# A change to a kernel

A Trainium2 kernel in raw Bass. Each change is traced through the code before it is run; then its result is given, and at the end why.

## The inputs

From the reference program:

~~~python
kernel_name = 'mk_gnn_ffn_d1_gnn_r8_944a0f'
~~~

The reference program's inputs, by name, type and shape:

~~~text
x: float32 [1250, 512]
src: int32 [40000]
dst: int32 [40000]
L0_gnn_W1: float32 [512, 256]
L0_gnn_b1: float32 [256]
L0_gnn_W2: float32 [256, 512]
L0_gnn_b2: float32 [512]
L0_ffn_W_gate: float32 [512, 8]
L0_ffn_b_gate: float32 [8]
L0_ffn_W_thr: float32 [512, 1]
L0_ffn_b_thr: float32 [1]
L0_ffn_W_exp: float32 [8, 512, 512]
L0_ffn_b_exp: float32 [8, 512]
~~~

## The kernel

This version passes the check below. Parts that the changes do not touch are left out, as marked.

~~~python
from contextlib import ExitStack
import concourse.bass as bass
from concourse import mybir
ALU = mybir.AluOpType
ACT = mybir.ActivationFunctionType
AX_X = mybir.AxisListType.X
F32 = mybir.dt.float32
F16 = mybir.dt.float16
I32 = mybir.dt.int32
I16 = mybir.dt.int16
ds = bass.ds
LN_EPS = 1e-5
MAX_THRESHOLD = 0.25
WSCALE = 64.0
def gnn_moe(nc, x, src, dst, W1, b1, W2, b2, Wg, bg, Wt, bt, We, be, out):
    N, D = x.shape
    C = W1.shape[1]
    NE = src.shape[0]
    EXP = We.shape[0]
    TILES = 10
    R = N // TILES
    KD = D // 128
    KC = C // 128
    EP = 125
# ... lines 25 to 28 left out
    HI = 5
    LO = 250
    SW = HI * LO
    WPT = 5
    NW = TILES * WPT
    PART = 4
# ... lines 35 to 41 left out
    SEG = 128
    SEGS = 3
    REC = 2 * SEGS
    HOT = SEGS * SEG
# ... lines 46 to 48 left out
    BANK = 512
# ... lines 50 to 53 left out
    with ExitStack() as ctx:
        def sb(name, shape, dt=F32):
            return ctx.enter_context(nc.sbuf_tensor(name, shape, dt))
        def sem(name):
            return ctx.enter_context(nc.semaphore(name))
        ps_g = ctx.enter_context(nc.psum_tensor("ps_g", [128, 5 * BANK], F32))
        ps_w = [ctx.enter_context(nc.psum_tensor(f"ps_w{i}", [128, BANK], F32)) for i in range(2)]
        ps_a = ctx.enter_context(nc.psum_tensor("ps_a", [128, BANK], F32))
        g_view = ps_g[:, 0:KC * SW].rearrange("p (c s) -> p c s", c=KC)
        RING = 4
        ps_exp = [ps_g[0:R, i * BANK:(i + 1) * BANK] for i in range(RING)]
        ps_gate = ps_g[0:R, RING * BANK:RING * BANK + TILES * 2 * G1].rearrange("p (t g) -> p t g", t=TILES)
        ps_t = [ps_a, ps_w[1]]
        ps_y = [ps_w[0][0:R, :]] + ps_exp
        YS = len(ps_y)
# ... lines 69 to 81 stand in the diff
        step_inv = sb("step_inv", [NW, 1])
        first_end = sb("first_end", [NW, 1])
        step_half = sb("step_half", [NW, 1])
# ... lines 85 to 89 left out
        x_sb = sb("x_sb", [R, TILES, D])
        w1_sb = sb("w1_sb", [128, KD, C])
        b1_all = sb("b1_all", [R, C])
        std_diag = [sb(f"std_diag{i}", [R, R]) for i in range(2)]
        w2_sb = sb("w2_sb", [128, KC, D])
        b2_sb = sb("b2_sb", [R, D])
# ... lines 96 to 103 stand in the diff
        early = sb("early", [128, KC * SW])
        hi_a, hi_f, lo_f, pos_f = (early[0:ROWS, k * EP * GJ:(k + 1) * EP * GJ].rearrange("p (j e) -> p j e", j=GJ)
# ... lines 106 to 121 left out
        HOTS = 8
        split = sb("split", [128, HOTS * PART * HOT], F16)
        hot = [split[0:EP, b * PART * HOT:(b + 1) * PART * HOT].rearrange("p (c h) -> p c h", c=PART) for b in range(HOTS)]
        stats1 = sb("stats1", [R, TILES, 6])
        mv1 = sb("mv1", [R, TILES, 2])
        std1 = sb("std1", [R, TILES])
# ... lines 128 to 143 stand in the diff
        rstd2 = sb("rstd2", [R, TILES])
        shift2 = sb("shift2", [R, TILES])
# ... lines 146 to 151 stand in the diff
        lg_c = sb("lg_c", [R, TILES, EXP])
        ex = sb("ex", [R, TILES, EXP])
        ex_sum = sb("ex_sum", [R, TILES])
        ex_rec = sb("ex_rec", [R, TILES])
        te = sb("te", [R, TILES])
# ... lines 157 to 164 left out
        weight = sb("weight", [R, TILES, EXP])
        weight_s = sb("weight_s", [R, EXP, TILES])
# ... lines 167 to 170 left out
        wg_in, bg_in, be_in = sem("wg_in"), sem("bg_in"), sem("be_in")
        we_in = [sem(f"we_in{i}") for i in range(2)]
# ... lines 173 to 182 left out
        r_done, r_ready = sem("r_done"), sem("r_ready")
# ... lines 184 to 187 left out
        win_done, win_out = sem("win_done"), sem("win_out")
        win_moved = [sem(f"win_moved{q}") for q in range(WPT)]
        a_summed = sem("a_summed")
        g_done = sem("g_done")
        we_hi_done, we_lo_done = sem("we_hi_done"), sem("we_lo_done")
        wg_hi_done, wg_lo_done = sem("wg_hi_done"), sem("wg_lo_done")
        deg_done, deg_ready = sem("deg_done"), sem("deg_ready")
        g_out, y_done, xb_ready, x1_ready = sem("g_out"), sem("y_done"), sem("xb_ready"), sem("x1_ready")
        ln2_stats, ln2_mv, ln2_std, ln2_rstd = sem("ln2_stats"), sem("ln2_mv"), sem("ln2_std"), sem("ln2_rstd")
        ln2_shift = sem("ln2_shift")
        xn2_ready, xn2_turned, xhi_ready, xlo_ready = sem("xn2_ready"), sem("xn2_turned"), sem("xhi_ready"), sem("xlo_ready")
        gate_done, gate_step, exps_ready = sem("gate_done"), sem("gate_step"), sem("exps_ready")
        logits_ready = sem("logits_ready")
# ... lines 201 to 206 stand in the diff
        NORM_AT = {0: 2, 1: 4, 2: 5, 3: 6}
        STD_AT = {0: 0, 2: 1, 3: 2, 4: 3, 5: 4}
        RSTD_AT = {1: 0, 3: 1, 4: 2, 5: 3, 6: 4}
        LAST_SLOT = {2: 0, 4: 1, 5: 2, 6: 3, 7: 4, 8: 5, 9: 6}
        turn_bank = [ps_g[:, (3 + k) * BANK:(4 + k) * BANK] for k in range(2)]
# ... lines 212 to 217 stand in the diff
        def fixed_of(w):
            return next(n for end, n in FIXED if w < end)
# ... lines 220 to 223 left out
        def freed_by(w):
            return w - 2 if w < EARLY + 2 else w - 3 if w < EARLY + 4 else w - 4
# ... lines 226 to 237 stand in the diff
            sp.dma_start(dst_i[:, :, :], dst.rearrange("(g j e) -> g j e", j=GJ, e=EP)).then_inc(dst_in, 16)
            sp.dma_start(src_i[:, :, :], src.rearrange("(g j e) -> g j e", j=GJ, e=EP)).then_inc(src_in, 16)
            for j in range(TILES // 2):
                if j == 1:
                    sp.dma_start(w1_sb[:, :, :], W1.rearrange("(k p) c -> p k c", p=128)).then_inc(w1_in, 16)
                sp.dma_start(x_sb[0:112, 2 * j:2 * j + 2, :],
                             x[2 * j * R:(2 * j + 2) * R, :].rearrange("(t p) d -> p t d", p=R)[0:112, :, :]).then_inc(x_in[j], 16)
            sp.dma_start(b1_all[:, :], b1.partition_broadcast(R)).then_inc(b1_in, 16)
            def load_expert(e):
                sp.dma_start(stage[e % 2][:, :].rearrange("p (k f) -> p k f", k=KD),
                             We[e, :, :].rearrange("(k p) f -> p k f", p=128)).then_inc(we_in[e % 2], 16)
# ... lines 249 to 253 left out
            sp.dma_start(bg_sb[:, 0:EXP], bg.partition_broadcast(R)).then_inc(bg_in, 16)
            sp.dma_start(bg_sb[:, EXP:G1], bt.partition_broadcast(R)).then_inc(bg_in, 16)
            load_expert(0)
            load_expert(1)
            for w in range(NW):
                i, q = w // WPT, w % WPT
                sp.wait_ge(win_out, w + 1)
                if q == 0 and i >= 3:
                    sp.wait_ge(g_done, i - 2)
# ... lines 263 to 277 stand in the diff
            nc.gpsimd.memset(ident[:, :], 0.0).then_inc(const_base, 1)
            nc.gpsimd.memset(ones[:, :], 1.0).then_inc(const_ready, 1)
# ... lines 280 to 315 left out
            pool.wait_ge(self_base, 2)
            nc.gpsimd.affine_select(out=self_pos[0:WIN, :], in_=self_pos[0:WIN, :], compare_op=ALU.not_equal, fill=1.0,
# ... lines 318 to 323 stand in the diff
                act.dma_start(x_sb[112:R, a:z, :], x.rearrange("(t p) d -> p t d", p=R)[112:R, a:z, :]).then_inc(x_rest[k], 16)
            act.wait_ge(const_ready, 2)
            nc.scalar.activation(std1[:, 0:1], eps[0:R, :], ACT.Sqrt).then_inc(ln1_warm, 1)
            act.wait_ge(lo_ready, 5)
            def low_places(q):
                nc.scalar.activation(places[q][:, :, SEG:HOT], iota_lo[:, :].unsqueeze(1).broadcast_to([EP, PART, 2 * SEG]),
                                     ACT.Copy).then_inc(lo_ready, 1)
            def positions(w):
                nc.scalar.activation(places[w % WPT][:, :, 0:SEG], iota_pos[:, :, :], ACT.Identity,
                                     bias=win_base[:, w:w + 1], scale=1.0).then_inc(pos_ready, 1)
            def deviations(j):
                act.wait_ge(ln1_mv, 2 * j + 2)
                nc.scalar.activation(std1[:, 2 * j:2 * j + 2], mv1[:, 2 * j:2 * j + 2, 1], ACT.Sqrt, bias=eps[0:R, :],
                                     scale=1.0).then_inc(ln1_std, 1)
# ... lines 338 to 383 left out
            for k in range(SLOTS):
# ... lines 385 to 389 left out
                if k + XTS < TILES:
                    turned(k + XTS)
                if k in LAST_SLOT:
                    block_out(LAST_SLOT[k])
            rectified(TILES - 1)
            for w in range(max(LAST_SLOT.values()) + 1, NW):
# ... lines 396 to 405 stand in the diff
            def deviation(i):
                act.wait_ge(ln2_mv, i + 1)
                nc.scalar.activation(std2[:, i:i + 1], mv2[:, i, 1:2], ACT.Sqrt, bias=eps[0:R, :], scale=1.0).then_inc(ln2_std, 1)
            def norm(i):
                act.wait_ge(ln2_shift, i + 1)
                if i >= 2:
                    act.wait_ge(xn2_turned, i - 1)
                nc.scalar.activation(xn[i % 2][:, :], x_sb[:, i, :], ACT.Identity, bias=shift2[:, i:i + 1],
# ... lines 414 to 443 stand in the diff
            nc.vector.tensor_reduce(cmin[:, :], dst_i[:, :, :], AX_X, ALU.min).then_inc(prep, 1)
            nc.vector.tensor_reduce(cmax[:, :], dst_i[:, :, :], AX_X, ALU.max).then_inc(prep, 1)
            dve.wait_ge(const_ready, CONSTS)
            dve.wait_ge(prep, 2)
            nc.vector.tensor_tensor(above[:, :, :], last_row[:, :].unsqueeze(1).broadcast_to([ROWS, GJ, NW]),
                                    cmin[:, :].unsqueeze(2).broadcast_to([ROWS, GJ, NW]), ALU.is_ge).then_inc(prep, 1)
            nc.vector.tensor_tensor(below[:, :, :], base_row[:, :].unsqueeze(1).broadcast_to([ROWS, GJ, NW]),
                                    cmax[:, :].unsqueeze(2).broadcast_to([ROWS, GJ, NW]), ALU.is_le).then_inc(prep, 1)
# ... lines 452 to 559 left out
            def column_sum(i):
# ... lines 561 to 563 left out
                nc.vector.tensor_tensor(a_sum, a_t[0] if i == 1 else a_sum, a_t[i % 3], ALU.add).then_inc(a_summed, 1)
            for w in range(NW):
# ... lines 566 to 568 left out
                if w >= 3 * WPT + 1 and (w - 1) % WPT == 0:
                    column_sum((w - 1) // WPT - 2)
            column_sum(TILES - 2)
# ... lines 572 to 583 stand in the diff
            dve.wait_ge(b2_in, 16)
            dve.wait_ge(bg_in, 32)
            for i in range(TILES):
                nc.vector.scalar_tensor_tensor(out=x_sb[:, i, :], in0=b2_sb[:, :], scalar=deg1[:, i:i + 1], in1=x_sb[:, i, :],
                                               op0=ALU.mult, op1=ALU.add).then_inc(xb_ready, 1)
            def turn_over(i):
                if i < TILES:
                    dve.wait_ge(xb_ready, i + 1)
                    dve.wait_ge(y_done, i + 1)
                    nc.vector.tensor_tensor(x_sb[:, i, :], ps_y[i % YS], x_sb[:, i, :], ALU.add).then_inc(x1_ready, 1)
                if 1 <= i <= TILES:
                    dve.wait_ge(ln2_std, i)
                    nc.vector.reciprocal(rstd2[:, i - 1:i], std2[:, i - 1:i]).then_inc(ln2_rstd, 1)
                if i < TILES:
                    dve.wait_ge(x1_ready, i + 1)
                    nc.vector.bn_stats(stats2[:, i, :], x_sb[:, i, :]).then_inc(ln2_stats, 1)
                if 1 <= i <= TILES:
                    dve.wait_ge(ln2_rstd, i)
                    nc.vector.scalar_tensor_tensor(out=shift2[:, i - 1:i], in0=mv2[:, i - 1, 0:1], scalar=-1.0, in1=rstd2[:, i - 1:i],
                                                   op0=ALU.mult, op1=ALU.mult).then_inc(ln2_shift, 1)
                if i < TILES:
                    dve.wait_ge(ln2_stats, i + 1)
# ... lines 606 to 613 stand in the diff
                s[0] = s[0] + 1
                dve.wait_ge(gate_step, s[0])
            def per_tile(col):
                return col[:, :].unsqueeze(2).broadcast_to([R, TILES, EXP])
            def gate_weights():
# ... lines 619 to 641 left out
                step(nc.vector.scalar_tensor_tensor(out=wnone[:, :], in0=wsum[:, :], scalar=0.0, in1=wsum[:, :],
                                                    op0=ALU.is_equal, op1=ALU.add))
                step(nc.vector.reciprocal(wrec[:, :], wnone[:, :]))
                nc.vector.tensor_tensor(weight[:, :, :], picked[:, :, :], per_tile(wrec), ALU.mult).then_inc(weight_ready, 1)
                dve.wait_ge(weight_ready, 1)
# ... lines 647 to 689 stand in the diff
            pe.wait_ge(hits_ready, 2)
            for a in range(2):
                for j in range(GJ):
                    turned = nc.tensor.transpose(ps_g[0:NW, a * BANK + j * ROWS:a * BANK + (j + 1) * ROWS], hit_idx[:, a, j, :],
                                                 ident[0:ROWS, 0:ROWS])
# ... lines 695 to 763 left out
            def count(w):
# ... lines 765 to 771 left out
                def one_step():
                    turn = pe.snap(turn_reg)
                    for p, n in enumerate(parts_of(w)):
                        pe.wait_ge(hot_ready[p], turn)
                        for c in range(n):
                            mm = nc.tensor.matmul(bank[:, 0:LO], hot[hot_at(w, p)][:, c, 0:SEG], hot[hot_at(w, p)][:, c, SEG:SEG + LO],
# ... lines 778 to 786 left out
            for w in range(NW):
                count(w)
                if w < WPT + LAG:
                    nc.tensor.matmul(ps_w[w % 2][:, 0:2], zeros[0:1, 0:128], zeros[0:1, 0:2], start=False, stop=True,
                                     skip_group_check=True).then_inc(win_done, 1)
# ... lines 792 to 804 left out
            def y_tile(i):
                pe.wait_ge(g_out, 1 + sum(i >= z for a, z in G_PARTS))
                if i >= YS:
                    pe.wait_ge(x1_ready, i - YS + 1)
                elif i >= 1:
                    pe.wait_ge(g_out, len(G_PARTS))
                for c in range(KC):
                    y = nc.tensor.matmul(ps_y[i % YS], g_sb[:, c, tokens[i]], w2_sb[:, c, :], start=(c == 0), stop=(c == KC - 1))
                y.then_inc(y_done, 1)
# ... lines 814 to 820 stand in the diff
                    t = nc.tensor.transpose(ps_t[i % 2][:, k * 128:k * 128 + R], xn[i % 2][:, k * 128:(k + 1) * 128], ident[0:R, 0:R])
                t.then_inc(xn2_turned, 1)
            def gate(i):
                pe.wait_ge(xlo_ready, i + 1)
                if i == 0:
                    pe.wait_ge(wg_lo_done, 1)
                    pe.wait_ge(g_out, len(G_PARTS))
                for k in range(KD):
                    nc.tensor.matmul(ps_gate[:, i, :], xhi[:, k, tokens[i]], wg_2[:, k, :], start=(k == 0), stop=False,
                                     skip_group_check=True)
                for k in range(KD):
# ... lines 832 to 884 stand in the diff
def kernel(**inputs):
    import numpy as _np
# ... lines 887 to 902 left out
~~~

## The check

Each version is built for the chip and then run in the instruction-level simulator with its race detector on. The run must end, and the outputs must be finite and agree with the reference within bounds. A version can fail by a data race, a semaphore race, a deadlock, NaN or inf, wrong values, a read of memory that it has not written, or a refusal by the build. The simulator fills memory that was never written with NaN and refuses most reads of bytes that still belong to an earlier tile. The race detector takes semaphore waits and drains, with what follows from them, as order. Queue order serves between TensorE's matmuls and transposes, except in the row-tile case below; on another engine it does not order a compute instruction's write after an earlier compute instruction's read, whatever the distance. It also counts as data races, when nothing orders them, two engines on one PSUM bank and 32-partition quadrant, reads included; two matmuls from different row tiles of one tiling mode into one bank and quadrant; and two Pool instructions in which different Q7 cores both read or both write the same 16 partitions, the cores being counted from each operand's start partition. A wait on an engine's compute instruction covers its earlier compute instructions. Most reads of SBUF or PSUM bytes last written under another tensor's name are refused, padding included.

## Change 1, to the kernel above

~~~diff
--- before.py
+++ after.py
@@ -69,13 +69,25 @@
         ps_first = ps_exp + [ps_w[0][0:R, :], ps_a[0:R, :], ps_w[1][0:R, :]]
         FIRST_AT = (0, 1, 2, 3, 4, 5, 6, 0, 1, 4)
         FILL_AT = TILES - RING
+        PAIRS = TILES // 2
+        UNITS = PAIRS * (EXP - 1)
+        H = D // 2
+        ps_y4 = [ps_g[:, 4 * BANK:5 * BANK], ps_g[:, 3 * BANK:4 * BANK], ps_a[:, :], ps_w[1][:, :]]
+        ps_x3 = [ps_g[:, 2 * BANK:3 * BANK], ps_g[:, 0:BANK], ps_g[:, BANK:2 * BANK]]
+        Y_AFTER = (1, 4, 6, 7)
+        X_AFTER = (3, 8, 9)
+        ps_spare = ps_w[0]
+        BLOCKS = 7
+        B11, B21, B22, T1, T2, T3, T4 = range(BLOCKS)
+        S1, S2, S3, S4 = range(4)
         ident = sb("ident", [128, 128])
         self_pos = sb("self_pos", [128, SEG + HI - 1], F16)
         self_lo = sb("self_lo", [128, 2 * LO - WIN], F16)
         iota_pos = sb("iota_pos", [EP, PART, SEG], I16)
         iota_lo = sb("iota_lo", [EP, 2 * SEG], I16)
         win_base = sb("win_base", [EP, NW])
-        places = [sb(f"places{q}", [EP, PART, HOT], I16) for q in range(WPT)]
+        places_all = sb("places", [128, WPT * PART * HOT], I16)
+        places = [places_all[0:EP, q * PART * HOT:(q + 1) * PART * HOT].rearrange("p (c h) -> p c h", c=PART) for q in range(WPT)]
         base_row = sb("base_row", [ROWS, NW])
         last_row = sb("last_row", [ROWS, NW])
         step_col = sb("step_col", [NW, 1])
@@ -96,8 +108,11 @@
         wg_sb = sb("wg_sb", [128, KD, G1])
         bg_sb = sb("bg_sb", [R, G1])
         stage = [sb(f"stage{i}", [128, KD * D]) for i in range(2)]
-        we_hi = [sb(f"we_hi{i}", [128, KD * D], F16) for i in range(2)]
-        we_lo = [sb(f"we_lo{i}", [128, KD * D], F16) for i in range(2)]
+        wb_hi = [sb(f"wb_hi{i}", [128, BLOCKS, 2, H], F16) for i in range(2)]
+        wb_lo = [sb(f"wb_lo{i}", [128, BLOCKS, 2, H], F16) for i in range(2)]
+        we_hi = wb_hi[0][:, :, :, :].rearrange("p q k f -> p (q k f)")[:, 0:KD * D]
+        we_lo = wb_lo[0][:, :, :, :].rearrange("p q k f -> p (q k f)")[:, 0:KD * D]
+        t_sum = sb("t_sum", [128, 4, 2, H])
         wg_2 = sb("wg_2", [128, KD, 2 * G1], F16)
         src_i = sb("src_i", [ROWS, GJ, EP], I32)
         dst_i = sb("dst_i", [ROWS, GJ, EP], I32)
@@ -128,16 +143,32 @@
         rstd1 = sb("rstd1", [R, TILES])
         xn = [sb(f"xn{i}", [R, D]) for i in range(2)]
         XTS = 4
-        x_t = [sb(f"x_t{i}", [128, KD, R]) for i in range(XTS)]
-        r_sb = sb("r_sb", [R, TILES, C])
+        x_t_all = sb("x_t", [128, 2 * 4 * 2 * 128])
+        x_t = [x_t_all[:, i * KD * R:(i + 1) * KD * R].rearrange("p (k t) -> p k t", k=KD) for i in range(XTS)]
+        r_all = sb("r_sb", [128, TILES * C])
+        r_sb = r_all[0:R, :].rearrange("p (t c) -> p t c", t=TILES)
         counts = [sb(f"counts{i}", [SEG, LO]) for i in range(WPT)]
-        late = sb("late", [R, 4 * SW])
-        a_t = [late[:, i * SW:(i + 1) * SW] for i in range(3)]
-        a_sum = late[:, 3 * SW:4 * SW]
-        assert EXP * D <= 4 * SW
-        be_sb = late[:, 0:EXP * D].rearrange("p (e f) -> p e f", e=EXP)
+        late = sb("late", [128, 4 * SW])
+        a_t = [late[0:R, i * SW:(i + 1) * SW] for i in range(3)]
+        a_sum = late[0:R, 3 * SW:4 * SW]
+        assert KD * N <= 4 * SW
+        xt = late[:, 0:KD * N].rearrange("p (k n) -> p k n", k=KD)
         deg1 = sb("deg1", [R, TILES])
         g_sb = early[:, :].rearrange("p (c s) -> p c s", c=KC)
+        KB = 3 * EXP
+        be_in3 = early[0:KB, 0:D]
+        be_hi = early[0:KB, D:D + D // 2].bitcast(F16)
+        be_3 = early[:, D + D // 2:2 * D].bitcast(F16)
+        w_t = early[:, 2 * D:2 * D + N // 2].bitcast(F16)
+        w_3 = sb("w_3", [R, TILES, KB])
+        w_hi = sb("w_hi", [R, TILES, EXP], F16)
+        be_mask = sb("be_mask", [KB, 1])
+        W_GROUPS = ((0, 4), (4, 8), (8, TILES))
+        s_hi = places_all[:, 0:PAIRS * 4 * 2 * 128].bitcast(F16).rearrange("p (j c k t) -> p j c k t", j=PAIRS, c=4, k=2)
+        s_lo = r_all[:, 0:PAIRS * 4 * 128].bitcast(F16).rearrange("p (j c k t) -> p j c k t", j=PAIRS, c=4, k=2)
+        S_SLOTS = 3
+        s_sum = [flat.rearrange("p (c k t) -> p c k t", c=4, k=2) for flat in
+                 (x_t_all[:, 0:1024], x_t_all[:, 1024:2048], places_all[:, PAIRS * 1024:PAIRS * 1024 + 2048].bitcast(F32))]
         stats2 = sb("stats2", [R, TILES, 6])
         mv2 = sb("mv2", [R, TILES, 2])
         std2 = sb("std2", [R, TILES])
@@ -146,6 +177,7 @@
         assert 2 * KD * N <= HOTS * PART * HOT
         xhi = split[:, 0:KD * N].rearrange("p (k n) -> p k n", k=KD)
         xlo = split[:, KD * N:2 * KD * N].rearrange("p (k n) -> p k n", k=KD)
+        assert 2 * KD * N + 128 <= HOTS * PART * HOT
         lg_a = sb("lg_a", [R, TILES, G1])
         lg_b = sb("lg_b", [R, TILES, G1])
         lg_max = sb("lg_max", [R, TILES])
@@ -201,6 +233,13 @@
         weight_ready = sem("weight_ready")
         exp_done, acc_step = sem("exp_done"), sem("acc_step")
         bias_added, out_sent = sem("bias_added"), sem("out_sent")
+        xt_ready, s_pads, s_added, s_hi_done, s_lo_done = (sem("xt_ready"), sem("s_pads"), sem("s_added"), sem("s_hi_done"),
+                                                           sem("s_lo_done"))
+        t_added, wb_hi_done, wb_lo_done = sem("t_added"), sem("wb_hi_done"), sem("wb_lo_done")
+        product_done = sem("product_done")
+        mask_ready, be_hi_done, be_ready, bias_zeroed = sem("mask_ready"), sem("be_hi_done"), sem("be_ready"), sem("bias_zeroed")
+        w_hi_done, w_3_ready, w_turned, w_t_ready, bias_done = (sem("w_hi_done"), sem("w_3_ready"), sem("w_turned"),
+                                                                sem("w_t_ready"), sem("bias_done"))
         ln1_warm = sem("ln1_warm")
         CONSTS = 7
         SLOTS = TILES
@@ -212,6 +251,7 @@
         r_bank = [ps_g[0:R, (1 + k) * BANK:(1 + k) * BANK + C] for k in range(2)]
         mean_bank = ps_g[:, 2 * BANK:2 * BANK + C]
         G_PARTS = ((0, 1), (1, 5), (5, TILES))
+        SUMS_AT = {9: 0, 10: 1, 11: 2}
         tokens = [slice(i * R, (i + 1) * R) for i in range(TILES)]
         def parts_of(w):
             return next(parts for end, parts in STEPS if w < end)
@@ -226,12 +266,16 @@
         def moved(eng, tile):
             for q in range(WPT):
                 eng.wait_ge(win_moved[q], 16 * (tile + 1))
-        def expert_loop(eng, first, body, last):
-            first()
-            with eng.Fori(0, EXP // 2 - 1) as ii:
-                body(2 * ii + 1, 1, ii)
-                body(2 * ii + 2, 0, ii)
-            last(EXP - 1, 1)
+        PRODUCT, READ = {}, {}
+        for t in range(UNITS + 1):
+            for name, u in (("P1", t), ("P7", t - 1), ("P2", t), ("P3", t - 1), ("P6", t), ("P4", t - 1), ("P5", t)):
+                if 0 <= u < UNITS:
+                    PRODUCT[name, u] = len(PRODUCT) + 1
+            for name, u in (("P1", t), ("P7", t - 1), ("P3", t - 1), ("P6", t), ("P4", t - 1), ("P5", t)):
+                if 0 <= u < UNITS:
+                    READ[name, u] = TILES + len(READ) + 1
+        def expert_of(u):
+            return 1 + u // PAIRS
         block = ctx.enter_context(nc.Block())
         @block.sync
         def _(sp):
@@ -263,15 +307,18 @@
                     sp.wait_ge(a_summed, max(i - 3, 1))
                 sp.dma_start(a_t[i % 3][q * WIN:(q + 1) * WIN, :].rearrange("p (h l) -> p h l", h=HI),
                              counts[q][0:WIN * HI, :]).then_inc(win_moved[q], 16)
-            sp.wait_ge(g_done, TILES)
-            sp.wait_ge(deg_done, 1)
-            sp.dma_start(be_sb, be.rearrange("e f -> (e f)").partition_broadcast(R).rearrange("p (e f) -> p e f", e=EXP)).then_inc(be_in, 16)
-            for e in range(2, EXP):
-                sp.wait_ge(we_lo_done, e - 1)
+            sp.wait_ge(we_lo_done, 1)
+            load_expert(2)
+            sp.wait_ge(y_done, TILES)
+            for r in range(3):
+                sp.dma_start(be_in3[r * EXP:(r + 1) * EXP, :], be[:, :]).then_inc(be_in, 16)
+            for e in range(3, EXP):
+                sp.wait_ge(wb_lo_done, BLOCKS * (e - 2))
                 load_expert(e)
-            for i in range(TILES):
-                sp.wait_ge(acc_step, TILES * (EXP - 1) + i + 1 + RING)
-                sp.dma_start(out[i * R:i * R + 112, :], x_sb[0:112, i, :]).then_inc(out_sent, 16)
+            for u in range(UNITS - PAIRS, UNITS):
+                for name, i in (("P3", 2 * (u % PAIRS)), ("P4", 2 * (u % PAIRS) + 1)):
+                    sp.wait_ge(acc_step, READ[name, u])
+                    sp.dma_start(out[i * R:i * R + 112, :], x_sb[0:112, i, :]).then_inc(out_sent, 16)
             sp.wait_ge(out_sent, 32 * TILES)
         @block.gpsimd
         def _(pool):
@@ -318,6 +365,44 @@
                                     base=-(HI - 1), pattern=[[1, SEG + HI - 1]], channel_multiplier=-HI).then_inc(self_ready, 1)
             nc.gpsimd.affine_select(out=self_lo[0:WIN, :], in_=self_lo[0:WIN, :], compare_op=ALU.not_equal, fill=1.0,
                                     base=-(LO - WIN), pattern=[[1, 2 * LO - WIN]], channel_multiplier=-1).then_inc(self_ready, 1)
+            def block_sums(e):
+                w = stage[e % 2][:, :].rearrange("p (k f) -> p k f", k=KD)
+                b11, b12, b21, b22 = w[:, 0:2, 0:H], w[:, 0:2, H:D], w[:, 2:4, 0:H], w[:, 2:4, H:D]
+                pool.wait_ge(we_in[e % 2], 16 * (e // 2 + 1))
+                if e > 1:
+                    pool.wait_ge(wb_lo_done, BLOCKS * (e - 1))
+                nc.gpsimd.tensor_tensor(t_sum[:, T1 - T1, :, :], b12, b11, ALU.subtract).then_inc(t_added, 1)
+                nc.gpsimd.tensor_tensor(t_sum[:, T3 - T1, :, :], b22, b12, ALU.subtract).then_inc(t_added, 1)
+                pool.wait_ge(t_added, 4 * (e - 1) + 1)
+                nc.gpsimd.tensor_tensor(t_sum[:, T2 - T1, :, :], b22, t_sum[:, T1 - T1, :, :], ALU.subtract).then_inc(t_added, 1)
+                pool.wait_ge(t_added, 4 * (e - 1) + 3)
+                nc.gpsimd.tensor_tensor(t_sum[:, T4 - T1, :, :], b21, t_sum[:, T2 - T1, :, :], ALU.subtract).then_inc(t_added, 1)
+            def token_sums(j):
+                total = s_sum[j % S_SLOTS]
+                a1, a2 = xt[:, 0:2, tokens[2 * j]], xt[:, 2:4, tokens[2 * j]]
+                b1, b2 = xt[:, 0:2, tokens[2 * j + 1]], xt[:, 2:4, tokens[2 * j + 1]]
+                pool.wait_ge(xt_ready, 2 * j + 2)
+                if j >= S_SLOTS:
+                    pool.wait_ge(s_lo_done, j - S_SLOTS + 1)
+                nc.gpsimd.tensor_tensor(total[:, S1, :, 0:R], b1, b2, ALU.add).then_inc(s_added, 1)
+                nc.gpsimd.tensor_tensor(total[:, S3, :, 0:R], a1, b1, ALU.subtract).then_inc(s_added, 1)
+                pool.wait_ge(s_added, 4 * j + 1)
+                nc.gpsimd.tensor_tensor(total[:, S2, :, 0:R], total[:, S1, :, 0:R], a1, ALU.subtract).then_inc(s_added, 1)
+                pool.wait_ge(s_added, 4 * j + 3)
+                nc.gpsimd.tensor_tensor(total[:, S4, :, 0:R], a2, total[:, S2, :, 0:R], ALU.subtract).then_inc(s_added, 1)
+            pool.wait_ge(win_out, NW)
+            nc.gpsimd.memset(split[:, 2 * KD * N:2 * KD * N + 4], 0.0).then_inc(s_pads, 1)
+            block_sums(1)
+            pool.wait_ge(r_done, TILES)
+            for total in s_sum:
+                nc.gpsimd.memset(total[:, :, :, R:128], 0.0).then_inc(s_pads, 1)
+            for j in range(PAIRS):
+                token_sums(j)
+            pool.wait_ge(y_done, TILES)
+            nc.gpsimd.memset(be_3[:, :], 0.0).then_inc(bias_zeroed, 1)
+            nc.gpsimd.memset(w_t[:, :], 0.0).then_inc(bias_zeroed, 1)
+            for e in range(2, EXP):
+                block_sums(e)
         @block.scalar
         def _(act):
             def load_rest(k, a, z):
@@ -396,10 +481,24 @@
                 block_out(w)
                 if w == 30:
                     act.wait_ge(we_in[0], 16)
-                    nc.scalar.activation(we_hi[0][:, :], stage[0][:, :], ACT.Copy, scale=WSCALE).then_inc(we_hi_done, 1)
+                    nc.scalar.activation(we_hi, stage[0][:, :], ACT.Copy, scale=WSCALE).then_inc(we_hi_done, 1)
                 if w == 32:
                     act.wait_ge(wg_in, 32)
                     nc.scalar.activation(wg_2[:, :, 0:G1], wg_sb[:, :, :], ACT.Copy, scale=WSCALE).then_inc(wg_hi_done, 1)
+            def high_blocks(e):
+                w = stage[e % 2][:, :].rearrange("p (k f) -> p k f", k=KD)
+                hi = wb_hi[e % 2]
+                act.wait_ge(we_in[e % 2], 16 * (e // 2 + 1))
+                if e == 2:
+                    act.wait_ge(exp_done, TILES)
+                if e > 2:
+                    act.wait_ge(product_done, PRODUCT["P4", PAIRS * (e - 2) - 1])
+                nc.scalar.activation(hi[:, B11, :, :], w[:, 0:2, 0:H], ACT.Copy, scale=WSCALE).then_inc(wb_hi_done, 1)
+                nc.scalar.activation(hi[:, B21:B22 + 1, :, :].rearrange("p q k f -> p k q f"),
+                                     w[:, 2:4, :].rearrange("p k (q f) -> p k q f", q=2), ACT.Copy, scale=WSCALE).then_inc(wb_hi_done, 1)
+                act.wait_ge(t_added, 4 * e)
+                nc.scalar.activation(hi[:, T1:T4 + 1, :, :], t_sum[:, :, :, :], ACT.Copy, scale=WSCALE).then_inc(wb_hi_done, 1)
+            high_blocks(1)
             act.wait_ge(g_done, TILES)
             for a, z in G_PARTS:
                 nc.scalar.activation(g_sb[:, :, a * R:z * R], g_view[:, :, a * R:z * R], ACT.Copy).then_inc(g_out, 1)
@@ -414,30 +513,45 @@
                                      scale=rstd2[:, i:i + 1]).then_inc(xn2_ready, 1)
             def turn(i):
                 act.wait_ge(xn2_turned, i + 1)
-                nc.scalar.activation(xhi[:, :, tokens[i]], ps_t[i % 2][:, :].rearrange("p (k t) -> p k t", k=KD)[:, :, 0:R],
-                                     ACT.Copy).then_inc(xhi_ready, 1)
-            def high_part(e, par, m):
-                act.wait_ge(we_in[1 - par], 16 * (m + 2))
-                act.wait_ge(exp_done, TILES * e)
-                nc.scalar.activation(we_hi[1 - par][:, :], stage[1 - par][:, :], ACT.Copy, scale=WSCALE).then_inc(we_hi_done, 1)
-            def first_pass():
-                for i in range(TILES + 2):
-                    if i >= 2:
-                        turn(i - 2)
-                    if 1 <= i <= TILES:
-                        norm(i - 1)
-                    if i < TILES:
-                        deviation(i)
-                act.wait_ge(we_in[1], 16)
-                nc.scalar.activation(we_hi[1][:, :], stage[1][:, :], ACT.Copy, scale=WSCALE).then_inc(we_hi_done, 1)
-                act.wait_ge(logits_ready, 1)
-                nc.scalar.activation(ex[:, :, :], lg_c[:, :, :], ACT.Exp).then_inc(exps_ready, 1)
-                nc.scalar.activation(te[:, :], lg_a[:, :, EXP], ACT.Exp, scale=-1.0).then_inc(exps_ready, 1)
-            def last_pass(e, par):
-                for i in range(TILES):
-                    act.wait_ge(acc_step, TILES * e + i + 1 + RING)
+                turned_x = ps_t[i % 2][:, :].rearrange("p (k t) -> p k t", k=KD)[:, :, 0:R]
+                nc.scalar.activation(xt[:, :, tokens[i]], turned_x, ACT.Copy).then_inc(xt_ready, 1)
+                nc.scalar.activation(xhi[:, :, tokens[i]], turned_x, ACT.Copy).then_inc(xhi_ready, 1)
+            def high_sums(j):
+                act.wait_ge(s_pads, 1 + S_SLOTS)
+                act.wait_ge(s_added, 4 * (j + 1))
+                nc.scalar.activation(s_hi[:, j, :, :, :], s_sum[j % S_SLOTS], ACT.Copy).then_inc(s_hi_done, 1)
+            for i in range(TILES + 2):
+                if i >= 2:
+                    turn(i - 2)
+                if 1 <= i <= TILES:
+                    norm(i - 1)
+                if i < TILES:
+                    deviation(i)
+                if i in SUMS_AT:
+                    high_sums(SUMS_AT[i])
+            act.wait_ge(logits_ready, 1)
+            nc.scalar.activation(ex[:, :, :], lg_c[:, :, :], ACT.Exp).then_inc(exps_ready, 1)
+            nc.scalar.activation(te[:, :], lg_a[:, :, EXP], ACT.Exp, scale=-1.0).then_inc(exps_ready, 1)
+            for j in range(len(SUMS_AT), PAIRS):
+                high_sums(j)
+            act.wait_ge(weight_ready, 1)
+            nc.scalar.activation(w_hi[:, :, :], weight[:, :, :], ACT.Copy).then_inc(w_hi_done, 1)
+            act.wait_ge(w_hi_done, 1)
+            nc.scalar.activation(w_3[:, :, 0:2 * EXP].rearrange("p t (r e) -> p t r e", r=2),
+                                 w_hi[:, :, :].unsqueeze(2).broadcast_to([R, TILES, 2, EXP]), ACT.Copy).then_inc(w_3_ready, 1)
+            high_blocks(2)
+            act.wait_ge(be_in, 48)
+            nc.scalar.activation(be_hi, be_in3, ACT.Copy).then_inc(be_hi_done, 1)
+            act.wait_ge(bias_zeroed, 2)
+            for g, (a, z) in enumerate(W_GROUPS):
+                act.wait_ge(w_turned, g + 1)
+                nc.scalar.activation(w_t[0:KB, a * R:z * R], ps_spare[0:KB, 0:(z - a) * R], ACT.Copy).then_inc(w_t_ready, 1)
+            for e in range(3, EXP):
+                high_blocks(e)
+            for u in range(UNITS - PAIRS, UNITS):
+                for name, i in (("P3", 2 * (u % PAIRS)), ("P4", 2 * (u % PAIRS) + 1)):
+                    act.wait_ge(acc_step, READ[name, u])
                     act.dma_start(out[i * R + 112:(i + 1) * R, :], x_sb[112:R, i, :]).then_inc(out_sent, 16)
-            expert_loop(act, first_pass, high_part, last_pass)
         @block.vector
         def _(dve):
             dve.wait_ge(dst_in, 16)
@@ -572,12 +686,22 @@
             dve.wait_ge(wg_hi_done, 1)
             nc.vector.scalar_tensor_tensor(out=wg_2[:, :, G1:2 * G1], in0=wg_sb[:, :, :], scalar=WSCALE,
                                            in1=wg_2[:, :, 0:G1], op0=ALU.mult, op1=ALU.subtract).then_inc(wg_lo_done, 1)
-            def low_weights(e, par):
-                dve.wait_ge(we_hi_done, e + 1)
-                nc.vector.scalar_tensor_tensor(out=we_lo[par][:, :], in0=stage[par][:, :], scalar=WSCALE, in1=we_hi[par][:, :],
-                                               op0=ALU.mult, op1=ALU.subtract).then_inc(we_lo_done, 1)
-            low_weights(0, 0)
+            dve.wait_ge(we_hi_done, 1)
+            nc.vector.scalar_tensor_tensor(out=we_lo, in0=stage[0][:, :], scalar=WSCALE, in1=we_hi,
+                                           op0=ALU.mult, op1=ALU.subtract).then_inc(we_lo_done, 1)
+            def low_block(e, q):
+                w = stage[e % 2][:, :].rearrange("p (k f) -> p k f", k=KD)
+                of = {B11: w[:, 0:2, 0:H], B21: w[:, 2:4, 0:H], B22: w[:, 2:4, H:D]}
+                dve.wait_ge(wb_hi_done, 3 * (e - 1) + (1 if q == B11 else 2 if q <= B22 else 3))
+                nc.vector.scalar_tensor_tensor(out=wb_lo[e % 2][:, q, :, :], in0=of[q] if q <= B22 else t_sum[:, q - T1, :, :],
+                                               scalar=WSCALE, in1=wb_hi[e % 2][:, q, :, :],
+                                               op0=ALU.mult, op1=ALU.subtract).then_inc(wb_lo_done, 1)
+            for q in (B11, B21, B22):
+                low_block(1, q)
             column_sum(TILES - 1)
+            for q in (T1, T2, T3, T4):
+                low_block(1, q)
+            nc.vector.tensor_reduce(be_mask[:, :], ident[0:KB, EXP:2 * EXP], AX_X, ALU.add).then_inc(mask_ready, 1)
             dve.wait_ge(deg_done, 1)
             nc.vector.tensor_copy(deg1[:, :], ps_a[0:R, 0:TILES]).then_inc(deg_ready, 1)
             dve.wait_ge(deg_ready, 1)
@@ -606,8 +730,13 @@
                     nc.vector.bn_aggr(mv2[:, i, :], stats2[:, i, :]).then_inc(ln2_mv, 1)
                 if i >= 2:
                     dve.wait_ge(xhi_ready, i - 1)
-                    nc.vector.tensor_tensor(xlo[:, :, tokens[i - 2]], ps_t[i % 2][:, :].rearrange("p (k t) -> p k t", k=KD)[:, :, 0:R],
+                    dve.wait_ge(xt_ready, i - 1)
+                    nc.vector.tensor_tensor(xlo[:, :, tokens[i - 2]], xt[:, :, tokens[i - 2]],
                                             xhi[:, :, tokens[i - 2]], ALU.subtract).then_inc(xlo_ready, 1)
+            def low_sums(j):
+                dve.wait_ge(s_hi_done, j + 1)
+                nc.vector.tensor_tensor(s_lo[:, j, :, :, :], s_sum[j % S_SLOTS], s_hi[:, j, :, :, :],
+                                        ALU.subtract).then_inc(s_lo_done, 1)
             s = [0]
             def step(ins):
                 ins.then_inc(gate_step, 1)
@@ -647,43 +776,73 @@
                 nc.vector.tensor_scalar(weight_s[:, :, :].rearrange("p e t -> p t e"), weight[:, :, :], 1.0 / WSCALE, None,
                                         ALU.mult).then_inc(weight_ready, 1)
                 dve.wait_ge(weight_ready, 2)
-            def add_expert(e, par, i):
-                dve.wait_ge(exp_done, TILES * e + i + 1)
-                if not isinstance(e, int) or 0 < e < EXP - 1:
-                    dve.wait_ge(bias_added, TILES * (e - 1) + i + 1)
-                first = isinstance(e, int) and e == 0
-                nc.vector.scalar_tensor_tensor(out=x_sb[:, i, :], in0=ps_first[FIRST_AT[i]] if first else ps_exp[(TILES * par + i) % RING],
-                                               scalar=weight_s[:, ds(e, 1), i], in1=x_sb[:, i, :],
+            def add_first(i):
+                dve.wait_ge(exp_done, i + 1)
+                nc.vector.scalar_tensor_tensor(out=x_sb[:, i, :], in0=ps_first[FIRST_AT[i]], scalar=weight_s[:, 0, i:i + 1],
+                                               in1=x_sb[:, i, :], op0=ALU.mult, op1=ALU.add).then_inc(acc_step, 1)
+            def add_bias(i):
+                dve.wait_ge(bias_done, i + 1)
+                nc.vector.tensor_tensor(x_sb[:, i, :], ps_spare[0:R, :], x_sb[:, i, :], ALU.add).then_inc(bias_added, 1)
+            def add_product(name, u, bank, i, a, z, at):
+                dve.wait_ge(product_done, PRODUCT[name, u])
+                dve.wait_ge(acc_step, READ[name, u] - 2)
+                nc.vector.scalar_tensor_tensor(out=x_sb[:, i, a:z], in0=bank[0:R, at:at + z - a],
+                                               scalar=weight_s[:, expert_of(u), i:i + 1], in1=x_sb[:, i, a:z],
                                                op0=ALU.mult, op1=ALU.add).then_inc(acc_step, 1)
-            def add_bias(e, i):
-                nc.vector.scalar_tensor_tensor(out=x_sb[:, i, :], in0=be_sb[:, ds(e, 1), :], scalar=weight[:, i, ds(e, 1)],
-                                               in1=x_sb[:, i, :], op0=ALU.mult, op1=ALU.add).then_inc(bias_added, 1)
-            def first_pass():
-                for i in range(TILES + 2):
-                    turn_over(i)
-                gate_weights()
-                for i in range(TILES):
-                    add_expert(0, 0, i)
-                    if i == 0:
-                        dve.wait_ge(be_in, 16)
-                    dve.wait_ge(acc_step, i + 1 + RING)
-                    add_bias(0, i)
-                    if i == 4:
-                        low_weights(1, 1)
-            def one_pass(e, par, m):
-                for i in range(TILES):
-                    add_expert(e, par, i)
-                    dve.wait_ge(acc_step, TILES * e + i + 1 + RING)
-                    add_bias(e, i)
-                    if i == 4:
-                        low_weights(e + 1, 1 - par)
-            def last_pass(e, par):
-                for i in range(TILES):
-                    dve.wait_ge(bias_added, TILES * (e - 1) + i + 1)
-                    add_bias(e, i)
-                    dve.wait_ge(bias_added, TILES * e + i + 1)
-                    add_expert(e, par, i)
-            expert_loop(dve, first_pass, one_pass, last_pass)
+            for i in range(TILES + 2):
+                turn_over(i)
+                if i in SUMS_AT:
+                    low_sums(SUMS_AT[i])
+            gate_weights()
+            for i in range(TILES):
+                add_first(i)
+                if i == 2:
+                    dve.wait_ge(w_hi_done, 1)
+                    nc.vector.tensor_tensor(w_3[:, :, 2 * EXP:KB], weight[:, :, :], w_hi[:, :, :], ALU.subtract).then_inc(w_3_ready, 1)
+                if i in (5, 7):
+                    low_sums(len(SUMS_AT) + (i - 5) // 2)
+            for u in range(UNITS + 1):
+                e, j = expert_of(u), u % PAIRS
+                left, right = 2 * j, 2 * j + 1
+                was_left, was_right = 2 * ((u - 1) % PAIRS), 2 * ((u - 1) % PAIRS) + 1
+                y, x = ps_y4[u % 4], ps_x3[u % 3]
+                y_was, x_was = ps_y4[(u - 1) % 4], ps_x3[(u - 1) % 3]
+                bias = j == 0 and 3 <= e < EXP
+                lows = {1: (B11, B21), 2: (B22, T1), 3: (T2, T3), 4: (T4,)}.get(j, ()) if e < EXP - 1 else ()
+                if u < UNITS:
+                    add_product("P1", u, y, left, 0, H, 0)
+                if u == UNITS:
+                    dve.wait_ge(acc_step, READ["P5", u - 1])
+                if u >= 1:
+                    add_product("P7", u - 1, y_was, was_right, H, D, 0)
+                if lows:
+                    low_block(e + 1, lows[0])
+                if bias:
+                    dve.wait_ge(acc_step, READ["P7", u - 1])
+                    add_bias(2 * (e - 3))
+                    dve.wait_ge(bias_added, 2 * (e - 3) + 1)
+                if u >= 1:
+                    add_product("P3", u - 1, x_was, was_left, 0, D, 0)
+                if u < UNITS:
+                    add_product("P6", u, y, left, H, D, 0)
+                if bias:
+                    dve.wait_ge(acc_step, READ["P6", u])
+                    add_bias(2 * (e - 3) + 1)
+                    dve.wait_ge(bias_added, 2 * (e - 3) + 2)
+                if u >= 1:
+                    add_product("P4", u - 1, y_was, was_right, 0, H, 0)
+                if lows[1:]:
+                    low_block(e + 1, lows[1])
+                if u < UNITS:
+                    add_product("P5", u, x, right, H, D, H)
+                if u == 4:
+                    dve.wait_ge(be_hi_done, 1)
+                    dve.wait_ge(bias_zeroed, 2)
+                    dve.wait_ge(mask_ready, 1)
+                    nc.vector.tensor_scalar(be_mask[:, :], be_mask[:, :], -1.0, None, ALU.mult).then_inc(mask_ready, 1)
+                    dve.wait_ge(mask_ready, 2)
+                    nc.vector.scalar_tensor_tensor(out=be_3[0:KB, :], in0=be_hi, scalar=be_mask[:, :], in1=be_in3,
+                                                   op0=ALU.mult, op1=ALU.add).then_inc(be_ready, 1)
         @block.tensor
         def _(pe):
             pe.wait_ge(const_ready, CONSTS)
@@ -814,7 +973,7 @@
             def turn(i):
                 pe.wait_ge(xn2_ready, i + 1)
                 if i > 1:
-                    pe.wait_ge(xlo_ready, i - 1)
+                    pe.wait_ge(xhi_ready, i - 1)
                 if i == 0:
                     pe.wait_ge(deg_ready, 1)
                 for k in range(KD):
@@ -832,53 +991,106 @@
                     gt = nc.tensor.matmul(ps_gate[:, i, 0:G1], xlo[:, k, tokens[i]], wg_2[:, k, 0:G1], start=False,
                                           stop=(k == KD - 1), skip_group_check=True)
                 gt.then_inc(gate_done, 1)
-            def expert_tile(e, par, i):
-                if not isinstance(e, int) or e > 0:
-                    pe.wait_ge(acc_step, TILES * e + i + 1)
-                    bank = ps_exp[(TILES * par + i) % RING]
+            def first_expert(i):
+                bank = ps_first[FIRST_AT[i]]
+                if FIRST_AT[i] in FIRST_AT[:i]:
+                    pe.wait_ge(acc_step, 1 + FIRST_AT.index(FIRST_AT[i]))
+                elif i < RING:
+                    pe.wait_ge(x1_ready, YS + 2 + i)
+                elif i == RING:
+                    pe.wait_ge(x1_ready, YS + 1)
                 else:
-                    bank = ps_first[FIRST_AT[i]]
-                    if FIRST_AT[i] in FIRST_AT[:i]:
-                        pe.wait_ge(acc_step, RING + 1 + FIRST_AT.index(FIRST_AT[i]))
-                    elif i < RING:
-                        pe.wait_ge(x1_ready, YS + 2 + i)
-                    elif i == RING:
-                        pe.wait_ge(x1_ready, YS + 1)
-                    else:
-                        pe.wait_ge(xlo_ready, TILES - 2 + i - RING)
+                    pe.wait_ge(xhi_ready, TILES - 2 + i - RING)
                 for k in range(KD):
-                    hi_w = we_hi[par][:, k * D:(k + 1) * D]
-                    lo_w = we_lo[par][:, k * D:(k + 1) * D]
+                    hi_w = we_hi[:, k * D:(k + 1) * D]
+                    lo_w = we_lo[:, k * D:(k + 1) * D]
                     nc.tensor.matmul(bank, xhi[:, k, tokens[i]], hi_w, start=(k == 0), stop=False)
                     nc.tensor.matmul(bank, xhi[:, k, tokens[i]], lo_w, start=False, stop=False)
                     mm = nc.tensor.matmul(bank, xlo[:, k, tokens[i]], hi_w, start=False, stop=(k == KD - 1))
                 mm.then_inc(exp_done, 1)
-            def first_pass():
-                pe.sem_inc(acc_step, RING)
-                for i in range(4):
-                    y_tile(i)
-                for i in range(TILES):
-                    turn(i)
-                    if i + 4 < TILES:
-                        y_tile(i + 4)
-                    if i > 0:
-                        gate(i - 1)
-                    if i == FILL_AT:
-                        pe.wait_ge(we_lo_done, 1)
-                    if i >= FILL_AT:
-                        expert_tile(0, 0, i - FILL_AT)
-                gate(TILES - 1)
-                for i in range(RING, TILES):
-                    expert_tile(0, 0, i)
-            def one_pass(e, par, m):
-                pe.wait_ge(we_lo_done, e + 1)
-                for i in range(TILES):
-                    expert_tile(e, par, i)
-            def last_pass(e, par):
-                pe.wait_ge(we_lo_done, e + 1)
-                for i in range(TILES):
-                    expert_tile(e, par, i)
-            expert_loop(pe, first_pass, one_pass, last_pass)
+            for i in range(4):
+                y_tile(i)
+            for i in range(TILES):
+                turn(i)
+                if i + 4 < TILES:
+                    y_tile(i + 4)
+                if i > 0:
+                    gate(i - 1)
+                if i == FILL_AT:
+                    pe.wait_ge(we_lo_done, 1)
+                if i >= FILL_AT:
+                    first_expert(i - FILL_AT)
+            gate(TILES - 1)
+            for i in range(RING, TILES):
+                first_expert(i)
+            def tile_of(i, k):
+                at = k * N + i * R
+                return split[:, at:at + 128], split[:, KD * N + at:KD * N + at + 128]
+            def sum_of(j, c, k):
+                return s_hi[:, j, c, k, :], s_lo[:, j, c, k, :]
+            def product(u, halves, q, out_cols, opens):
+                par = expert_of(u) % 2
+                for k, (hi_x, lo_x) in enumerate(halves):
+                    nc.tensor.matmul(out_cols, hi_x, wb_hi[par][:, q, k, :], start=(opens and k == 0), stop=False, skip_group_check=True)
+                    nc.tensor.matmul(out_cols, hi_x, wb_lo[par][:, q, k, :], start=False, stop=False, skip_group_check=True)
+                    mm = nc.tensor.matmul(out_cols, lo_x, wb_hi[par][:, q, k, :], start=False, stop=(k == 1), skip_group_check=True)
+                mm.then_inc(product_done, 1)
+            def turn_weights(g):
+                a, z = W_GROUPS[g]
+                if g == 0:
+                    pe.wait_ge(w_3_ready, 2)
+                    pe.wait_ge(acc_step, TILES)
+                else:
+                    pe.wait_ge(w_t_ready, g)
+                for i in range(a, z):
+                    t = nc.tensor.transpose(ps_spare[0:KB, (i - a) * R:(i - a + 1) * R], w_3[:, i, :], ident[0:R, 0:R])
+                t.then_inc(w_turned, 1)
+            def bias_tile(i):
+                if i == 0:
+                    pe.wait_ge(w_t_ready, len(W_GROUPS))
+                    pe.wait_ge(be_ready, 1)
+                else:
+                    pe.wait_ge(bias_added, i)
+                nc.tensor.matmul(ps_spare[0:R, :], w_t[:, tokens[i]], be_3[:, :], start=True, stop=True).then_inc(bias_done, 1)
+            for u in range(UNITS + 1):
+                e, j = expert_of(u), u % PAIRS
+                left, right = 2 * j, 2 * j + 1
+                y, x = ps_y4[u % 4][:, 0:H], ps_x3[u % 3]
+                y_was, x_was = ps_y4[(u - 1) % 4][:, 0:H], ps_x3[(u - 1) % 3]
+                j_was = (u - 1) % PAIRS
+                bias = j == 0 and 3 <= e < EXP
+                if bias:
+                    bias_tile(2 * (e - 3))
+                if u < UNITS:
+                    if u == 0:
+                        pe.wait_ge(s_pads, 1 + S_SLOTS)
+                    if j == 0:
+                        pe.wait_ge(wb_lo_done, BLOCKS * e)
+                    pe.wait_ge(acc_step, Y_AFTER[u] if u < 4 else READ["P4", u - 4])
+                    product(u, (tile_of(left, 0), tile_of(left, 1)), B11, y, True)
+                if u >= 1:
+                    pe.wait_ge(acc_step, READ["P6", u - 1])
+                    product(u - 1, (sum_of(j_was, S3, 0), sum_of(j_was, S3, 1)), T3, y_was, False)
+                if u < UNITS:
+                    pe.wait_ge(acc_step, X_AFTER[u] if u < 3 else READ["P3", u - 3])
+                    product(u, (tile_of(left, 2), tile_of(left, 3)), B21, x[:, 0:H], True)
+                if u >= 1:
+                    pe.wait_ge(acc_step, READ["P5", u - 1])
+                    product(u - 1, (sum_of(j_was, S4, 0), sum_of(j_was, S4, 1)), B22, x_was[:, H:D], False)
+                if bias:
+                    bias_tile(2 * (e - 3) + 1)
+                if u < UNITS:
+                    if e == 1:
+                        pe.wait_ge(s_lo_done, j + 1)
+                    pe.wait_ge(acc_step, READ["P1", u])
+                    product(u, (sum_of(j, S2, 0), sum_of(j, S2, 1)), T2, y, False)
+                if u >= 1:
+                    pe.wait_ge(acc_step, READ["P7", u - 1])
+                    product(u - 1, (tile_of(2 * j_was + 1, 2), tile_of(2 * j_was + 1, 3)), T4, y_was, False)
+                if u < UNITS:
+                    product(u, (sum_of(j, S1, 0), sum_of(j, S1, 1)), T1, x[:, H:D], False)
+                if 1 <= u < 1 + len(W_GROUPS):
+                    turn_weights(u - 1)
 _INS = ['x', 'src', 'dst', 'L0_gnn_W1', 'L0_gnn_b1', 'L0_gnn_W2', 'L0_gnn_b2', 'L0_ffn_W_gate', 'L0_ffn_b_gate',
         'L0_ffn_W_thr', 'L0_ffn_b_thr', 'L0_ffn_W_exp', 'L0_ffn_b_exp']
 _OUTS = [((1250, 512), 'float32')]
~~~

### Trace

1. The diff, hunk by hunk:
 - Constants: seven-product scheme, banks `ps_y4`, `ps_x3`, `ps_spare`, and tables `Y_AFTER`, `X_AFTER`.
 - SBUF: `places_all`, `wb_hi`/`wb_lo`, `t_sum`, `x_t_all`, `r_all`. `late` becomes `xt`; bias operands go in `early`; sums go in places, r_sb and x_t; pads go in `split`.
 - Semaphores: new names, and tables `PRODUCT` and `READ`.
 - SP: new loads of `be` and experts, output waits on `READ`.
 - Pool: `block_sums`, `token_sums`, memsets.
 - ACT: `high_blocks`, `turn`, `high_sums`, the `w_3` and `w_t` parts.
 - DVE: `low_block`, `low_sums`, `add_product`, `add_bias`.
 - PE: `first_expert`, `product`, `turn_weights`, `bias_tile`.

2. Shapes. N=1250, R=125, D=512, KD=4. Two g chunks of 1250 columns fit five banks, so KC=2 and C=256. An even EXP with EXP*512 ≤ 5000 points to 8; bias tiles 2*(e-3) for e=3..7 then cover 0..9. Thus UNITS=35 and KB=24.

3. Is the algebra right? y holds P1=A11·B11, read into left 0:H. Adding S2·T2 (P6) gives left H:D. Adding S3·T3 (P7) gives right H:D. `T4` is b21-T2, so adding A22·T4 gives right 0:H with a plus sign. x has A12·B21 in 0:H and S1·T1 in H:D, read into right H:D; S4·B22 is added, then all of x goes to left. All four output blocks match the direct product.

4. Does `start=False` on P5 accumulate stale data? P2 opens x[:, 0:H] with `start=(opens and k == 0)` over 128 output partitions. The Trainium skill's PSUM page says this clears the bits of the whole bank in every written quadrant. P5 then overwrites H:D and P3 adds. P6, P7 and P4 add to y's set bits. Sound.

5. Do the tables match issue order? PE slot t issues P1(t), P7(t-1), P2(t), P3(t-1), P6(t), P4(t-1), P5(t), equal to `PRODUCT`. DVE issues P1, P7, P3, P6, P4, P5, equal to `READ`. First trip: P1(0)=11, P6(0)=12, P5(0)=13; then P1(1)=14, P7(0)=15, P3(0)=16, P6(1)=17, P4(0)=18, P5(1)=19.

6. Is x_sb read before the preceding write lands? `acc_step >= READ-2` leaves one read outstanding. P7(0) waits 13, covering P5(0) on tile 1 H:D. P3(0) waits 14, covering P6(0). At u=35, P7(34) directly follows P5(34), and the added `READ["P5", u - 1]` wait closes it. `add_bias` waits for P7 or P6 first, and the following products wait for `bias_added`.

7. Bank handover. `Y_AFTER`: bank 4 held the gates, read before add_first(0), value 1; bank 3 tile 3, value 4; ps_a tile 5, value 6; ps_w[1] tile 6, value 7. `X_AFTER`: bank 2 tile 2, value 3; bank 0 tiles 0 and 7, value 8; bank 1 tiles 1 and 8, value 9. Later y waits READ P4(u-4) and x waits READ P3(u-3), the last read of each. Inside a unit, P6 waits READ P1, P7 waits P6, P4 waits P7, P3 waits P5. No PE write meets a DVE read in a bank.

8. Firsts. Tile 5 on ps_a waits xhi_ready 9 (turn 8), tile 6 on ps_w[1] waits 10 (turn 9). ACT reads ps_t for `xt`, then `xhi`, and DVE reads `xt` and `xhi`, not ps_t, so `xhi_ready` suffices. Tiles 7, 8, 9 wait acc_step 1, 2, 5. `turn_weights(0)` waits 10, covering tile 9's read of ps_spare.

9. Are the padded stationary columns written? Tile 9, k=3, low part starts at 5000+3750+1125=9875 and ends at 10003. Pool zeros 10000:10004 after win_out 50, and PE waits s_pads 4. Other tiles spill into neighbouring written columns. The three sum buffers have R:128 zeroed, and token sums touch 0:R only.

10. Alias lifetimes. s_hi takes 5120 of 7680 places elements and s_sum[2] takes 5120:7168, byte 10240 being 4-aligned. s_lo fills 2560 fp32 of r_sb exactly; x_t_all has 2048. Writers follow win_out 50, r_done 10 or the g/y chain. `xt` is 5000 columns of `late`; ACT gets there through PE turn(0), which follows deg. Bias data in `early` ends at 1649 of 2500, after y_done 10. Base names are unchanged within each tensor.

11. Weight double buffers. Expert 2 overwrites the we_hi alias after exp_done 10. Expert e waits PRODUCT P4 of unit 5(e-2)-1, the last product of expert e-2. load_expert(3) waits 7 low blocks, which cover every reader of stage[1]. Pool rewrites t_sum after 7(e-1); T2 waits +1 and T4 waits +3, the right producers.

12. Is there a cycle early on? ACT trip 9: turn(7), norm(8), deviation(9), then high_sums(0), needing Pool's four adds from xt_ready 2. DVE has issued turn_over(9) before low_sums(0). token_sums(3) needs s_lo_done 1 and token_sums(4) needs 2, both from the turn_over loop, so ACT's high_sums(3), (4) and w_hi precede DVE's waits at add_first 2, 5, 7. It clears.

13. Later cycles? DVE at u=1 needs wb_hi_done 4 and 5, ACT's high_blocks(2) before any w_turned wait. At u=2, the T1 low needs 6, via t_added 8 and seven low blocks, all issued. PE u=5 needs 14 low blocks; T4 lands at DVE u=4. ACT high_blocks(3) waits P4(4), in PE slot 5. At u=10, bias_tile(0) precedes P1, DVE adds it before P3, bias_tile(1) waits bias_added 1 before P6. No loop.

14. Bias operand. Mask is 1 on rows 8..15, then -1; be_3 rows become hi, residual, hi, against w_3's hi, hi, residual. Rows 24..127 are zeroed in both, with bias_zeroed 2 waited. Transpose groups take at most 500 columns. `w_3_ready` has two producers but is waited only at its total, 2; `be_in` at 48 of 48.

15. Outputs. P3 is last for left tiles, P4 for right; tile 8 and 9 biases precede unit 34's reads. Twenty DMAs give 320=32*TILES. Growth is 12288+8192+192 bytes plus small tensors; printed buffers come to about 191 KiB of the skill's 208 KiB, left-out ones aside. Pool touches no PSUM.

16. Weighing. No fault was found. The riskiest access is the back-to-back accumulation into x_sb with a distance-two wait, closed by `dve.wait_ge(acc_step, READ[name, u] - 2)` and the extra P5 wait at the end. The forecast is a pass; what remains open is unseen lines and split-precision rounding.

Verdict before the run: it passes the check (chance of passing: 86 in 100).

### Result

The version passed the check. It also gave the right result on a Trainium2 chip.

## Why change 1 passed

A near version failed with a data race:

~~~text
RaceCondition: Single-core race (core 0)
READ(x_sb) without proper synchronization with prior op WRITE(x_sb) which is DVE instruction #558, but this READ is only synchronized with DVE instructions through #557.
[cut]
~~~

From that version to this one:

~~~diff
--- before.py
+++ after.py
@@ -812,4 +812,6 @@
                 if u < UNITS:
                     add_product("P1", u, y, left, 0, H, 0)
+                if u == UNITS:
+                    dve.wait_ge(acc_step, READ["P5", u - 1])
                 if u >= 1:
                     add_product("P7", u - 1, y_was, was_right, H, D, 0)
~~~

The easiest break was the in-place chain on `x_sb`. `add_product` waits only for `READ[name, u] - 2`, so it leaves the immediately preceding read-modify-write uncovered.

In a middle slot DVE runs P5(u-1), P1(u), P7(u-1). There `READ - 2` for P7 is exactly P5(u-1), the last writer of `x_sb[:, right, H:D]`.

At `u == UNITS` no P1 is issued. `READ` gives P4(33)=216, P5(34)=217, P7(34)=218, so P7's own wait is 216. Its `product_done` wait adds nothing: PE's P7 waited only for P6(34)=215. P7 then reads tile 9, H:D, which P5(34) has just written. `dve.wait_ge(acc_step, READ["P5", u - 1])` raises the wait to 217.

The near version lacks that line. Its message reports a DVE write to `x_sb`, #558, with the read ordered only through #557. The pair is P5(34) as #558 and P7(34) as the reader, with P4(33) as #557: the one wait that differs raises only P7(34)'s order, from 216 to 217, and the race is gone.

The rule comes from the message and the check: a wait or an explicit drain is needed between dependent DVE instructions. The Trainium skill's VectorE page agrees, since its DRAIN does not make a same-engine read-after-write safe. P3(34) waits 217 and P4(34) waits 218, which cover their operands' writers.

The trace in hindsight. The forecast was right. Step 6 decided it: it found that P7(34) directly follows P5(34) and quoted the closing wait, and step 16 named the same access as the riskiest. Recounted: 210 reads after 10 make 220 in all, P7(34)=218, its own wait 216, the added wait 217. The first-slot values in step 5, the handover values in step 7, the columns 9875 to 10003 in step 9 and the 12288-byte growth in step 15 also recount correctly. Step 2 inferred EXP as 8 from its bounds, and step 15's space total rested partly on left-out buffers; the pass settles that the build has room. The rounding doubt is settled too.

To carry over. When a pipelined loop orders in-place updates by a wait a fixed number of instructions back, recount the distance in the trips whose guards drop an instruction, above all the last. There two dependent updates on one engine can become neighbours.
